# Transformer block with adaLN, differential attention and top-two expert feed-forward

A Trainium2 kernel in raw Bass, and a series of changes to it. Each change is traced through the code, then its result is given.

The kernel runs 32 batches of 256 rows through attention and routing in one software-pipelined loop, in which each engine's `body` handles several batches at different stages. Static iterations fill and drain the pipeline, and a `Fori` over pairs of batches covers the middle. The routed rows are scattered to DRAM by expert, DVE builds the tables `tile_exp` and `tile_row`, and a ring of eight slots carries tiles of 128 rows through the expert products. A last loop, `final`, adds the two expert results of each row, scales them and adds `xres`. Semaphores order the work: an `Event` turns a batch number and a step into a count, and an engine waits for that count before it reuses or reads a buffer, its own earlier work included.

## The inputs

The reference program's inputs, by name, type and shape:

~~~text
L0_attn_X: float32 [32, 256, 128]
L0_attn_W_q: float32 [256, 128]
L0_attn_W_k: float32 [256, 128]
L0_attn_W_v: float32 [256, 128]
L0_attn_W_o: float32 [128, 256]
L0_attn_lambda_q1: float32 [16, 8]
L0_attn_lambda_k1: float32 [16, 8]
L0_attn_lambda_q2: float32 [16, 8]
L0_attn_lambda_k2: float32 [16, 8]
L0_attn_rms_scale: float32 [16]
L0_ffn_router_w: float32 [8, 128]
L0_ffn_router_b: float32 [8]
L0_ffn_gate_w: float32 [8, 512, 128]
L0_ffn_up_w: float32 [8, 512, 128]
L0_ffn_down_w: float32 [8, 128, 512]
L0_c: float32 [32, 128]
L0_wmod: float32 [128, 768]
~~~

## The kernel

This version passes the check below. Parts that the changes do not touch are left out, as marked.

~~~python
import concourse.bass as bass
from concourse import mybir
from contextlib import ExitStack
import numpy as np
F32 = mybir.dt.float32
BF16 = mybir.dt.bfloat16
I32 = mybir.dt.int32
U32 = mybir.dt.uint32
ALU = mybir.AluOpType
ACT = mybir.ActivationFunctionType
AX = mybir.AxisListType
P = 128
NB, SEQ, DIM = 32, 256, 128
NH, DH = 16, 8
NT = SEQ // P
NE, FF = 8, 512
FCH = FF // P
TILES = NB * NT
HU = NH // 2
EPS = 1e-5
LAMBDA_INIT = 0.8
SCALE = DH ** -0.5
NEG = -1e30
SLOTS = 6
HALF_ROWS = SLOTS * DH
QK_ROWS = 2 * HALF_ROWS
MAX_ROWS = 2 * 3
ALL_ROWS = QK_ROWS + MAX_ROWS
Q_SLOTS = (0, 0, 0, 1, 1, 2)
K_RUNS = ((0, 3), (3, 2), (5, 1))
VW = 32
ROUTED = 2 * NB * SEQ
REGION = NB * SEQ + P
RING = 8
FFN_TILES = -(-(ROUTED // P + NE - 1) // RING) * RING
LAST_PADS = FFN_TILES - ROUTED // P + 1
SORTED_ROWS = NE * REGION + LAST_PADS * P
RW = DIM + 2
SKIPPED = 1 << 20
BANK = 512
PAIRS = NH // 2
NBANKS = 3 * PAIRS
SETUP_LAM, SETUP_SILU, SETUP_ROWS, SETUP_DONE = 6, 9, 19, 21
ROUTE_DIFF, ROUTE_BOTH, ROUTE_ROWS, ROUTE_STEPS = 6, 9, 15, 17
NEWTON = 12
class Batch:
    def __init__(self, pair, c):
        self.pair_reg, self.c = pair, c
        self.static = pair is None
        self.n = c if pair is None else pair * 2 + c
        self.par = c % 2
        self.half = c // 2 if pair is None else pair + c // 2
    def plus(self, d):
        return Batch(self.pair_reg, self.c + d)
class Event:
    def __init__(self, sem, per=1):
        self.sem, self.per = sem, per
    def at(self, b, k=None):
        return b.n * self.per + (self.per if k is None else k)
def wait(eng, event, b, k=None):
    if b.static and (b.c < 0 or event.at(b, k) <= 0):
        return
    assert b.c * event.per + (event.per if k is None else k) > 0
    eng.wait_ge(event.sem, event.at(b, k))
def wait_half(eng, event, b):
    if b.static and b.c < 0:
        return
    assert b.c >= 0
    eng.wait_ge(event.sem, (b.half + 1) * event.per)
def adaln_block(nc, x, w_qk, w_v, w_o, lambdas, rms_col, router_w, router_b, gate_w, up_w, down_w,
                c_t, w_mod, ident, mask_q, before, iota, ramp, pair_no, tile_no, filler, out):
    ctx = ExitStack()
    with ctx:
        def sb(name, shape, dt=F32):
            return ctx.enter_context(nc.sbuf_tensor(name, shape, dt))
        def ps(name, shape, dt=F32):
            return ctx.enter_context(nc.psum_tensor(name, shape, dt))
        def sem(name):
            return ctx.enter_context(nc.semaphore(name))
        def ev(name, per=1):
            return Event(sem(name), per)
        def dram(name, shape, dt=F32):
            return nc.dram_tensor(name, shape, dt, kind="Internal").ap()
# ... lines 84 to 137 left out
        NV = NT * NH + 2 * NT
# ... lines 139 to 189 left out
        stats1 = ev("stats1", NT + NT)
        xn_ready = ev("xn_ready", NT)
        xt_ps = ev("xt_ps")
        ht_ready = ev("ht_ready")
# ... lines 194 to 198 left out
        NSAVE = SLOTS + 3
        parts_saved = ev("parts_saved", 16 * NSAVE)
        NLOAD = 1 + 2 * len(K_RUNS)
# ... lines 202 to 217 left out
        rec_step = ev("rec_step", 8)
        on2_ready = ev("on2_ready", 4)
        o_ready = ev("o_ready")
        osq_ready = ev("osq_ready")
        rms_sum = ev("rms_sum")
        newton = sem("newton")
        on_ready = ev("on_ready")
        ont_ps = ev("ont_ps")
        ont_ready = ev("ont_ready")
# ... lines 227 to 229 left out
        stats2 = ev("stats2", NT + NT)
        xn2_ready = ev("xn2_ready", NT)
        h2_step = ev("h2_step", 2)
        h2_copied = ev("h2_copied")
# ... lines 234 to 238 left out
        rank_ps = ev("rank_ps")
        scattered = [ev(f"scattered{i}", 64) for i in range(2)]
        tables = sem("tables")
        filled = sem("filled")
# ... lines 243 to 248 left out
        hid_ready = sem("hid_ready")
        hid_t_ps = sem("hid_t_ps")
        hid_t_ready = sem("hid_t_ready")
        down_ps = sem("down_ps")
        rows_ready = sem("rows_ready")
        pairs_stored = [sem(f"pairs_stored{r}") for r in range(RING)]
        fin_loaded = [ev(f"fin_loaded{i}", 48) for i in range(2)]
        fin_step = ev("fin_step", 3)
        fin_stored = [ev(f"fin_stored{i}", 16) for i in range(2)]
        block = ctx.enter_context(nc.Block())
        CONSTS = 20
        LEAD, TAIL = 4, 3
        FIRST_FULL, LAST_FULL = TAIL + 1, NB - 1 - LEAD
        LOOPED = (LAST_FULL - FIRST_FULL + 1) // 2 * 2
        def iterations(eng, body):
            for i in range(-LEAD, FIRST_FULL):
                body(Batch(None, i))
            base = FIRST_FULL
            with eng.Fori(0, LOOPED // 2) as pair:
                body(Batch(pair, base))
                body(Batch(pair, base + 1))
            for i in range(base + LOOPED, NB + TAIL):
                body(Batch(None, i))
        def settle(eng):
            eng.sem_inc(waits_met, 1)
        def active(b):
            return not b.static or 0 <= b.c < NB
        MISC0 = [(ht_ready, 1, 2), (r_ready, 1, 2), (r_ready, 2, 2), (on2_ready, 3, -1),
                 (v_ready, 1, 1), (on2_ready, 1, 0)]
        MISC1 = [(ont_ready, 1, -2), (nmt_ready, 2, 0), (attn_scaled, 1, -2), (h2t_ready, 1, -3),
                 (route, 1, -3), (on2_ready, 4, -1), (route, ROUTE_STEPS, -3), (nmt_ready, 1, 1),
                 (on2_ready, 2, 0)]
        def mix_free(pe, i, bank, turn):
            readers = (MISC0, MISC1)[bank]
            for back in range(1, 4 * len(readers)):
                event, k, d = readers[(turn - back) % len(readers)]
                b = i.plus(d + (turn - back) // len(readers))
                if active(b):
                    wait(pe, event, b, k)
                    return
                if b.static and b.c < 0 and back > 3 * len(readers):
                    return
        pool_f = kt[:].rearrange("p a t h k -> p (a t h k)").bitcast(F32)
# ... lines 292 to 304 left out
        rows_out, at = carve(at, RING, DIM)
        assert at <= 4 * 2 * HU * SEQ // 2
        p_gate = p_exp[:, 0:2, :]
        p_up = p_max
# ... lines 309 to 312 left out
        NF = 2 * NT * DIM
# ... lines 314 to 316 left out
        class Tile:
            def __init__(self, reg, c):
                self.static = reg is None
                self.reg, self.c = reg, c
                self.n = c if reg is None else reg * RING + c
                self.slot = c % RING
                self.turn = c // RING if reg is None else reg + c // RING
            def plus(self, d):
                return Tile(self.reg, self.c + d)
        def t_active(j):
            return not j.static or 0 <= j.c < FFN_TILES
        def t_wait(eng, s, j, per=1, k=None):
            v = j.n * per + (per if k is None else k)
            if j.static and (j.c < 0 or v <= 0):
                return
            eng.wait_ge(s, v)
        def tiles(eng, body):
            for c in range(-1, RING):
                body(Tile(None, c))
            with eng.Fori(1, FFN_TILES // RING - 1) as reg:
                for c in range(RING):
                    body(Tile(reg, c))
            for c in range(FFN_TILES - RING, FFN_TILES + 2):
                body(Tile(None, c))
        TABLE_STEPS = 17
        def ffn_sp(sp):
            sp.wait_ge(tables, 1)
            for e in range(NE):
                start = sp.value_load(endi[0:1, e:e + 1], min_val=0, max_val=SORTED_ROWS - LAST_PADS * P)
                if e < NE - 1:
                    sp.dma_start(rows_sorted[bass.ds(start, P), :], fill[:, :]).then_inc(filled, 16)
                else:
                    sp.dma_start(rows_sorted[bass.ds(start, LAST_PADS * P), :].rearrange("(m p) r -> p m r", p=P),
                                 fill[:].unsqueeze(1).to_broadcast([P, LAST_PADS, RW])).then_inc(filled, 16)
            sp.wait_ge(tables, TABLE_STEPS)
            sp.wait_ge(filled, 16 * NE)
            for i in range(2):
                sp.wait_ge(scattered[i].sem, scattered[i].per * NB // 2)
            sp.wait_ge(pv_done.sem, PAIRS * NB)
            def load(j):
                if not t_active(j):
                    return
                if not (j.static and j.c < RING):
                    sp.wait_ge(pairs_stored[j.slot], 16 * j.turn)
                row = sp.value_load(tile_row[0:1, bass.ds(j.n, 1)], min_val=0, max_val=SORTED_ROWS - P)
                sp.dma_start(rows_in[:, j.slot, :], rows_sorted[bass.ds(row, P), :]).then_inc(rows_loaded[j.slot], 16)
            for c in range(RING):
                load(Tile(None, c))
            with sp.Fori(1, FFN_TILES // RING) as reg:
                for c in range(RING):
                    load(Tile(reg, c))
            for r in range(RING):
                sp.wait_ge(pairs_stored[r], 16 * (FFN_TILES // RING))
            def final(b):
                wait(sp, fin_step, b.plus(-2))
                for j in range(2):
                    sp.dma_start(fin_in[:, b.par, j, :].rearrange("p (t c) -> p t c", t=NT),
                                 pair_out[bass.ds(b.n * SEQ + j * NB * SEQ, SEQ), :].rearrange("(t p) c -> p t c", p=P)
                                 ).then_inc(fin_loaded[b.par].sem, 16)
                sp.dma_start(fin_gb[:, b.par, :], mod_rows[bass.ds(b.n, 1), 3 * DIM:4 * DIM].to_broadcast([P, DIM])
                             ).then_inc(fin_loaded[b.par].sem, 16)
            for c in range(2):
                final(Batch(None, c))
            with sp.Fori(0, NB // 2 - 1) as pair:
                for c in range(2):
                    final(Batch(pair, c + 2))
        def ffn_products(pe):
            pe.wait_ge(ffn_w_loaded, 48)
            pe.wait_ge(tables, TABLE_STEPS)
            def body(j):
                j1, jt, jd = j.plus(1), j.plus(-1), j.plus(-2)
                if t_active(j1):
                    pe.wait_ge(rows_loaded[j1.slot], 16 * (j1.turn + 1))
                    t_wait(pe, row_t_ready, j1.plus(-1))
                    nc.tensor.transpose(p_row_t, rows_in[:, j1.slot, 0:DIM], idf[:]).then_inc(row_t_ps, 1)
                if t_active(j):
                    w0 = pe.value_load(tile_exp[0:1, bass.ds(j.n, 1)], min_val=0, max_val=(NE - 1) * FF)
                    t_wait(pe, row_t_ready, j)
                    t_wait(pe, gate_done, j.plus(-2))
                    nc.tensor.matmul(p_gate[:, j.c % 2, :], rows_t[:, j.c % 2, :], wg[:, bass.ds(w0, FF)],
                                     start=True, stop=True).then_inc(gate_ps, 1)
                    t_wait(pe, hid_ready, j.plus(-2))
                    nc.tensor.matmul(p_up[:, j.c % 2, :], rows_t[:, j.c % 2, :], wu[:, bass.ds(w0, FF)],
                                     start=True, stop=True).then_inc(up_ps, 1)
                if t_active(jt):
                    t_wait(pe, hid_ready, jt)
                    t_wait(pe, hid_t_ready, jt.plus(-2))
                    for f in range(FCH):
                        m = nc.tensor.transpose(p_hid_t[:, jt.c % 2, f * P:(f + 1) * P], hid[:, jt.c % 2, f * P:(f + 1) * P], idf[:])
                    m.then_inc(hid_t_ps, 1)
                if t_active(jd):
                    w0 = pe.value_load(tile_exp[0:1, bass.ds(jd.n, 1)], min_val=0, max_val=(NE - 1) * FF)
                    t_wait(pe, hid_t_ready, jd)
                    t_wait(pe, rows_ready, jd.plus(-1))
                    for f in range(FCH):
                        m = nc.tensor.matmul(p_down, hid_t[:, jd.c % 2, f * P:(f + 1) * P],
                                             wd[:, bass.ds(w0 + f * P, P)], start=(f == 0), stop=(f == FCH - 1))
                    m.then_inc(down_ps, 1)
            tiles(pe, body)
        def ffn_activations(act):
            def body(j):
                jd = j.plus(-2)
                if t_active(j):
                    t_wait(act, gate_ps, j)
                    t_wait(act, hid_ready, j.plus(-2))
                    nc.scalar.activation(act_g[:, j.c % 2, :], p_gate[:, j.c % 2, :], ACT.Silu).then_inc(gate_done, 1)
                if t_active(jd):
                    t_wait(act, down_ps, jd)
                    if not (jd.static and jd.c < RING):
                        act.wait_ge(pairs_stored[jd.slot], 16 * jd.turn)
                    nc.scalar.activation(rows_out[:, jd.slot, :], p_down, ACT.Copy,
                                         scale=rows_in[:, jd.slot, DIM + 1:DIM + 2]).then_inc(rows_ready, 1)
            tiles(act, body)
            def final(b):
                wait(act, fin_step, b)
                act.dma_start(out[bass.ds(b.n, 1)].rearrange("a (t p) c -> p (a t) c", p=P),
                              fin_out[:, b.par, :].rearrange("p (t c) -> p t c", t=NT)).then_inc(fin_stored[b.par].sem, 16)
            for c in range(2):
                final(Batch(None, c))
            with act.Fori(0, NB // 2 - 1) as pair:
                for c in range(2):
                    final(Batch(pair, c + 2))
            for i in range(2):
                act.wait_ge(fin_stored[i].sem, 16 * NB // 2)
        def ffn_vector(dve):
            V = nc.vector
            count = [0]
            def step(ins):
                count[0] += 1
                ins.then_inc(tables, 1)
                dve.wait_ge(tables, count[0])
            dve.wait_ge(route.sem, ROUTE_STEPS * NB)
            step(V.tensor_copy(endi[:], carry[:]))
            step(V.tensor_tensor(ends[:], carry[:], posm_ramp[:], ALU.subtract))
            step(V.tensor_scalar(ntil[:].bitcast(I32), ends[:], float(P - 1), None, ALU.add))
            step(V.tensor_scalar(ntil[:].bitcast(I32), ntil[:].bitcast(I32), P.bit_length() - 1, None, ALU.logical_shift_right))
            step(V.tensor_copy(first[:], ntil[:].bitcast(I32)))
            step(V.tensor_scalar(jump[:], first[:], -float(P), float(REGION), ALU.mult, ALU.add))
            for e in range(1, NE - 1):
                step(V.tensor_tensor(first[:, e:e + 1], first[:, e:e + 1], first[:, e - 1:e], ALU.add))
            ge = pool_f[:, 0:FFN_TILES * (NE - 1)].rearrange("p (j e) -> p j e", e=NE - 1)
            sums = pool_f[:, FFN_TILES * NE:FFN_TILES * (NE + 1)]
            dve.wait_ge(pv_done.sem, PAIRS * NB)
            step(V.tensor_tensor(ge, tileno[:].unsqueeze(2).to_broadcast([P, FFN_TILES, NE - 1]),
                                 first[:, 0:NE - 1].unsqueeze(1).to_broadcast([P, FFN_TILES, NE - 1]), ALU.is_ge))
            step(V.reduce_sum(sums, ge, AX.X))
            V.tensor_scalar(tile_exp[:], sums, float(FF), None, ALU.mult)
            step(V.tensor_tensor(ge, ge, jump[:, 0:NE - 1].unsqueeze(1).to_broadcast([P, FFN_TILES, NE - 1]), ALU.mult))
            step(V.reduce_sum(sums, ge, AX.X))
            step(V.scalar_tensor_tensor(tile_row[:], tileno[:], float(P), sums, ALU.mult, ALU.add))
            assert count[0] == TABLE_STEPS, count
            def body(j):
                j1, jt = j.plus(1), j.plus(-1)
                if t_active(j1):
                    t_wait(dve, row_t_ps, j1)
                    t_wait(dve, up_ps, j1.plus(-2))
                    V.tensor_copy(rows_t[:, j1.c % 2, :], p_row_t).then_inc(row_t_ready, 1)
                if t_active(j):
                    t_wait(dve, gate_done, j)
                    t_wait(dve, up_ps, j)
                    t_wait(dve, hid_t_ps, j.plus(-2))
                    V.tensor_tensor(hid[:, j.c % 2, :], act_g[:, j.c % 2, :], p_up[:, j.c % 2, :], ALU.mult).then_inc(hid_ready, 1)
                if t_active(jt):
                    t_wait(dve, hid_t_ps, jt)
                    t_wait(dve, down_ps, jt.plus(-2))
                    V.tensor_copy(hid_t[:, jt.c % 2, :], p_hid_t[:, jt.c % 2, :]).then_inc(hid_t_ready, 1)
            tiles(dve, body)
            def final(b):
                wait_half(dve, fin_loaded[b.par], b)
                if not (b.static and b.c < 2):
                    wait_half(dve, fin_stored[b.par], b.plus(-2))
                fo = fin_out[:, b.par, :].rearrange("p (t c) -> p t c", t=NT)
                V.tensor_tensor(fin_out[:, b.par, :], fin_in[:, b.par, 0, :], fin_in[:, b.par, 1, :], ALU.add).then_inc(fin_step.sem, 1)
                wait(dve, fin_step, b, 1)
                V.tensor_tensor(fo, fo, fin_gb[:, b.par, :].unsqueeze(1).to_broadcast([P, NT, DIM]), ALU.mult).then_inc(fin_step.sem, 1)
                wait(dve, fin_step, b, 2)
                V.tensor_tensor(fin_out[:, b.par, :], fin_out[:, b.par, :], xres[:, bass.ds(b.n * SEQ, SEQ)], ALU.add).then_inc(fin_step.sem, 1)
            for c in range(2):
                final(Batch(None, c))
            with dve.Fori(0, NB // 2 - 1) as pair:
                for c in range(2):
                    final(Batch(pair, c + 2))
        def ffn_pool(pool):
            def store(j):
                t_wait(pool, rows_ready, j)
                settle(pool)
                nc.gpsimd.indirect_dma_start(pair_out, bass.IndirectOffsetOnAxis(rows_in[:, j.slot, DIM:DIM + 1].bitcast(U32), 0),
                                             rows_out[:, j.slot, :], None, bounds_check=ROUTED - 1, oob_is_err=False
                                             ).then_inc(pairs_stored[j.slot], 16)
            for c in range(RING):
                store(Tile(None, c))
            with pool.Fori(1, FFN_TILES // RING) as reg:
                for c in range(RING):
                    store(Tile(reg, c))
# ... lines 511 to 525 left out
            def body(i):
                b = i.plus(4)
                if active(b):
                    wait(sp, stats1, b.plus(-2), 1)
                    sp.dma_start(xres[:, bass.ds(b.n * SEQ, SEQ)].rearrange("p (t c) -> p t c", t=NT),
                                 x[bass.ds(b.n, 1)].rearrange("a (t p) c -> p (a t) c", p=P)
                                 ).then_inc(x_loaded[b.par].sem, 16)
                b = i.plus(-1)
                if active(b):
                    wait(sp, h2_step, b.plus(-2))
                    sp.dma_start(mods[:, b.par, :, :],
                                 mod_rows[bass.ds(b.n, 1), 0:3 * DIM].rearrange("a (j c) -> a j c", j=3)
                                 .to_broadcast([P, 3, DIM])).then_inc(mods_loaded[b.par].sem, 16)
                b = i.plus(1)
                if active(b):
                    load_unit(b, 1)
                b = i
                if active(b):
                    move_max(b, 1)
                b = i.plus(2)
                if active(b):
                    wait(sp, l_ready, b)
                    for s, part in enumerate(Q_SLOTS):
                        buf = (part_h, part_m, part_l)[part]
                        sp.dma_start(q_parts[bass.ds(b.n, 1), :, s, :, :, :].rearrange("a t d h k -> (a d h) t k"),
                                     buf[:, 0, :].rearrange("p (t k) -> p t k", t=2)
                                     ).then_inc(parts_saved.sem, 16)
                    for part, buf in enumerate((part_h, part_m, part_l)):
                        sp.dma_start(k_parts[bass.ds(b.n, 1), :, part, :, :, :].rearrange("a t d h k -> (a d h) t k"),
                                     buf[:, 1, :].rearrange("p (t k) -> p t k", t=2)
                                     ).then_inc(parts_saved.sem, 16)
                    wait(sp, parts_saved, b)
                    load_unit(b, 0)
                b = i.plus(1)
                if active(b):
                    move_max(b, 0)
# ... lines 562 to 585 left out
        def _(pe):
# ... lines 587 to 595 left out
            def scores_for_max(b, h, n, rows):
# ... lines 597 to 600 left out
                if n >= 2:
                    wait(pe, max_done, b, n - 1)
                else:
                    wait(pe, max_done, b.plus(-1), NBANKS - 1 + n)
                if rows == 1:
# ... lines 606 to 640 left out
            def outputs(b, g):
# ... lines 642 to 644 left out
                if g % 2 == 0:
                    wait(pe, ot_ready, b, g // 2) if g else wait(pe, ot_ready, b.plus(-1))
                for tile in range(NT):
                    n = SEQ if tile == 0 else P
# ... lines 649 to 676 left out
            def body(i):
                bA, bV, b1, b2, bC, bW, bR = (i.plus(d) for d in (2, 1, 1, 0, -1, -2, -3))
                for s in range(NH):
# ... lines 680 to 694 left out
                    if s == 0 and active(bA):
                        mix_free(pe, i, 0, 0)
                        wait(pe, xn_ready, bA)
                        for tile in range(NT):
                            m = nc.tensor.transpose(p_mix[:, 0, tile * P:(tile + 1) * P], xn[:, tile, :], idf[:])
                        m.then_inc(xt_ps.sem, 1)
                    if s == 0 and active(bW):
                        mix_free(pe, i, 1, 0)
                        wait(pe, on_ready, bW)
                        for half in range(2):
                            for tile in range(NT):
# ... lines 706 to 768 left out
        def _(act):
# ... lines 770 to 780 left out
            def exp_bank(b, n):
                g, k = n // 3, n % 3
                wait(act, exp_ps, b, n + 1)
                if k == 0:
                    wait(act, pv_done, b, g - 1) if g >= 2 else wait(act, pv_done, b.plus(-1), PAIRS - 1 + g)
                nc.scalar.activation(probs[:, g % 2, k, :], p_exp[:, k, :], ACT.Exp, scale=SCALE).then_inc(exp_done.sem, 1)
            def copy_max(b, w):
# ... lines 788 to 798 left out
            def body(i):
                bA, bV, b1, b2, bC, bW, bR = (i.plus(d) for d in (2, 1, 1, 0, -1, -2, -3))
                for s in range(NH):
                    if active(b2):
                        exp_bank(b2, s + s // 2)
                        if s % 2:
                            exp_bank(b2, s + s // 2 + 1)
                    if s == 0 and active(bA):
                        wait(act, xt_ps, bA)
                        wait(act, v_ps, bA.plus(-2))
                        nc.scalar.activation(ht[:, bA.par, :], p_mix[:, 0, 0:SEQ], ACT.Identity,
                                             bias=sa_t[:, bass.ds(bA.n, 1)], scale=ca_t[:, bass.ds(bA.n, 1)]
                                             ).then_inc(ht_ready.sem, 1)
                    if s == 0 and active(bW):
                        wait(act, ont_ps, bW)
                        nc.scalar.copy(ont[:].rearrange("p a k -> p (a k)"), p_mix[:, 1, :]).then_inc(ont_ready.sem, 1)
                    if s in (6, 10, 14) and active(b2):
                        copy_outputs(b2, (s - 6) // 4)
                    if s == 2 and active(bC):
                        copy_outputs(bC, 3)
                    if s == 1 and active(bA):
                        high_part(bA, 0)
                    if s == 1 and active(b2):
                        copy_max(b2, 1)
                    if s == 2 and active(bA):
                        middle_part(bA, 0)
                    if s == 3 and active(bA):
                        high_part(bA, 1)
                    if s == 3 and active(bR):
                        wait(act, h2t_ps, bR)
                        nc.scalar.copy(h2t[:], p_mix[:, 1, 0:SEQ]).then_inc(h2t_ready.sem, 1)
                    if s == 4 and active(bA):
                        middle_part(bA, 1)
                    if s == 6 and active(bR):
                        wait(act, route, bR, ROUTE_DIFF)
                        nc.scalar.activation(gexp[:], gdiff[:], ACT.Exp).then_inc(gexp_ready.sem, 1)
                    if s == 5 and active(bR):
                        wait(act, h2_step, bR)
                        nc.scalar.copy(h2[:, bR.par, 1, :, 0:DIM], h2[:, bR.par, 0, :, 0:DIM]).then_inc(h2_copied.sem, 1)
                    if s == 8 and active(bV):
                        wait(act, v_ps, bV)
                        wait(act, pv_done, bV.plus(-2))
                        nc.scalar.copy(v[:, bV.par, :, :, 0:2 * DH].rearrange("p t h d -> p (t h) d"),
                                       p_mix[:, 0, :].rearrange("p (j d) -> p j d", d=2 * DH)).then_inc(v_ready.sem, 1)
                    if s == 9 and active(b1):
                        copy_max(b1, 0)
# ... lines 845 to 847 left out
        def _(dve):
            count = [0]
            def step(ins):
                count[0] += 1
                ins.then_inc(setup_v, 1)
                dve.wait_ge(setup_v, count[0])
            V = nc.vector
            V.memset(kt[:].rearrange("p a t h k -> p (a t h k)").bitcast(U32), 0)
# ... lines 856 to 878 left out
            step(last)
            assert count[0] == SETUP_LAM
            dve.wait_ge(setup_a, 1)
            step(V.tensor_scalar(silu_t[:, 0, :], silu_t[:, 0, :], 1.0, None, ALU.add))
            step(V.reciprocal(silu_t[:, 1, :], silu_t[:, 0, :]))
            step(V.tensor_tensor(silu_t[:, 2, :], silu_t[:, 1, :], ct[:], ALU.mult))
            assert count[0] == SETUP_SILU
            dve.wait_ge(setup_t, 1)
            V.tensor_copy(sa_t[:], p_mix[:, 0, 0:NB])
# ... lines 888 to 890 left out
            for dst, src in ((0, p_max[0:NB, 0, 0:DIM]), (3, p_max[0:NB, 1, DIM:2 * DIM])):
# ... lines 892 to 895 left out
                step(V.tensor_tensor(mrow[:, dst, :], mtmp[:, 0, :], mtmp[:, 1, :], ALU.mult))
            assert count[0] == SETUP_ROWS
            dve.wait_ge(setup_a, 2)
            step(V.tensor_tensor(neg_lam[:], lams[:, 1, :], lams[:, 0, :], ALU.subtract))
            step(V.tensor_scalar(neg_lam[:], neg_lam[:], -LAMBDA_INIT, None, ALU.add))
            assert count[0] == SETUP_DONE
            def take_max(b, h, n, rows):
                w, h8, bank = h // HU, h % HU, n % 2
# ... lines 904 to 906 left out
                if rows == 1:
                    m = V.reduce_max(mx[:, w, 1, :, h8:h8 + 1].rearrange("p t o -> p (t o)"),
                                     p_max[:, bank, :].rearrange("p (t k) -> p t k", t=2), AX.X)
                else:
                    m = V.reduce_max(mx[:, w, 0, :, h8 - 1:h8 + 1],
                                     p_max[:, bank, :].rearrange("p (t h k) -> p t h k", t=2, h=2), AX.X)
# ... lines 913 to 921 left out
                V.tensor_copy(nm[:, w, :, 1, :], mrest[:]).then_inc(nm_step.sem, 1)
                wait(dve, nm_step, b, 4 * w + 3)
                V.tensor_tensor(nm[:, w, :, 2, :], mrest[:], nm[:, w, :, 1, :], ALU.subtract).then_inc(nm_step.sem, 1)
            def rest_part(b, j):
                wait(dve, h_ready, b, j + 1)
                wait(dve, l_ready, b.plus(-1), j + 1)
                V.tensor_tensor(rest[:, j, :], p_mix[:, 0, :], part_h[:, j, :], ALU.subtract).then_inc(r_ready.sem, 1)
            def normalise(b, w, tile, bank):
                k = 2 * w + tile
                wait(dve, ot_ps, b, k + 1)
                src = p_mix[:, bank, :].rearrange("p (h t d) -> p h t d", t=2, d=VW)
                r3 = rec[:].rearrange("p (h t) -> p h t", t=2)
                wait(dve, on2_ready, b, k) if k else wait(dve, on2_ready, b.plus(-1))
                V.reciprocal(r3, src[:, :, :, 2 * DH]).then_inc(rec_step.sem, 1)
                wait(dve, rec_step, b, 2 * k + 1)
                V.tensor_tensor(r3[:, :, 1], r3[:, :, 1], neg_lam[:, w * HU:(w + 1) * HU], ALU.mult).then_inc(rec_step.sem, 1)
                wait(dve, rec_step, b, 2 * k + 2)
                wait(dve, o_ready, b.plus(-1))
                V.tensor_tensor(on2[:, tile, w * HU:(w + 1) * HU].rearrange("p h t d -> p (h t) d"),
                                p_mix[:, bank, :].rearrange("p (j d) -> p j d", d=VW)[:, :, 0:2 * DH],
                                rec[:].unsqueeze(2).to_broadcast([P, 2 * HU, 2 * DH]), ALU.mult).then_inc(on2_ready.sem, 1)
            def layer_stats(b, which, event, mv, k0):
                for tile in range(NT):
                    V.bn_stats(stats[:, which, tile, :], xres[:, bass.ds(b.n * SEQ + tile * DIM, DIM)]).then_inc(event.sem, 1)
                for tile in range(NT):
                    wait(dve, event, b, tile + 1)
                    settle(dve)
                    V.bn_aggr(mv[:, tile, :], stats[:, which, tile, :]).then_inc(event.sem, 1)
            def inverse_roots(i):
                done = NEWTON * (i.n + LEAD)
                k = [0]
                def link(ins):
                    k[0] += 1
                    ins.then_inc(newton, 1)
                    dve.wait_ge(newton, done + k[0])
                V.tensor_scalar(var[:, 0:NT * NH], rms_ss[:], 1.0 / (2 * DH), EPS, ALU.mult, ALU.add)
                V.tensor_scalar(var[:, NT * NH:NT * NH + NT], mv1[:, :, 1], EPS, None, ALU.add)
                link(V.tensor_scalar(var[:, NT * NH + NT:NV], mv2[:, :, 1], EPS, None, ALU.add))
                link(V.tensor_scalar(nt1[:].bitcast(I32), var[:].bitcast(I32), 1, None, ALU.logical_shift_right))
                link(V.tensor_scalar(rstd[:].bitcast(I32), nt1[:].bitcast(I32), -1.0, float(0x5F3759DF), ALU.mult, ALU.add))
                for _ in range(3):
                    link(V.tensor_tensor(nt1[:], rstd[:], rstd[:], ALU.mult))
                    link(V.scalar_tensor_tensor(nt2[:], nt1[:], -0.5, var[:], ALU.mult, ALU.mult))
                    link(V.scalar_tensor_tensor(rstd[:], nt2[:], 1.5, rstd[:], ALU.add, ALU.mult))
                assert k[0] == NEWTON
            def body(i):
                bL, bA, bV, b1, b2, bC, bW, bR = (i.plus(d) for d in (3, 2, 1, 1, 0, -1, -2, -3))
                for s in range(NH):
                    n = s + s // 2
# ... lines 971 to 992 left out
                    if s == 5 and active(bR):
# ... lines 994 to 1013 left out
                        V.tensor_tensor(both[:], chosen[:, 0:NT, :], chosen[:, NT:2 * NT, :], ALU.add).then_inc(route.sem, 1)
                    if s == 6 and active(bC):
                        normalise(bC, 1, 0, 0)
                    if s == 7 and active(bC):
                        normalise(bC, 1, 1, 1)
                    if s == 8 and active(b1):
                        minus_max(b1, 0)
                    if s == 8 and active(bR):
# ... lines 1022 to 1026 left out
                        wait(dve, route, bR, 10)
                        for j in range(2):
                            ins = V.tensor_tensor(posm[:, j * NT:(j + 1) * NT, :], chosen[:, j * NT:(j + 1) * NT, :], pos[:], ALU.mult)
                        ins.then_inc(route.sem, 1)
                        wait(dve, route, bR, 11)
                        hrow = h2[:, bR.par].rearrange("p j t r -> p (j t) r")
                        V.reciprocal(hrow[:, 0:NT, DIM + 1], gden[:]).then_inc(route.sem, 1)
                        wait(dve, route, bR, 12)
                        V.reduce_sum(posf[:], posm[:], AX.X).then_inc(route.sem, 1)
                        wait(dve, route, bR, 14)
                        V.tensor_tensor(hrow[:, NT:2 * NT, DIM + 1], hrow[:, 0:NT, DIM + 1], gexp[:], ALU.mult)
                        V.tensor_copy(hrow[:, :, DIM].bitcast(I32), pairno[:])
                        V.tensor_copy(idx[:, bR.par, :], posf[:]).then_inc(route.sem, 1)
                        V.tensor_tensor(carry[:], carry[:], p_mix[:, 1, 2 * NE:3 * NE], ALU.add).then_inc(route.sem, 1)
                        wait(dve, route, bR, 15)
                        V.tensor_scalar(pairno[:], pairno[:], float(SEQ), None, ALU.add).then_inc(route.sem, 1)
                    if s == 9 and active(bL):
                        wait_half(dve, x_loaded[bL.par], bL)
                        settle(dve)
                        layer_stats(bL, 0, stats1, mv1, 0)
                    if s == 10 and active(bC):
                        wait(dve, osq_ready, bC)
                        V.reduce_sum(rms_ss[:], osq[:], AX.X).then_inc(rms_sum.sem, 1)
                    if s == 11:
                        if active(bC):
                            wait(dve, rms_sum, bC)
                        if active(bL):
                            wait(dve, stats1, bL)
                        if active(bW):
                            wait(dve, stats2, bW)
                        wait(dve, on_ready, bC.plus(-1)) if active(bC.plus(-1)) else None
                        wait(dve, xn_ready, bL.plus(-1)) if active(bL.plus(-1)) else None
                        wait(dve, xn2_ready, bW.plus(-1)) if active(bW.plus(-1)) else None
                        inverse_roots(i)
                    if s == 12 and active(bL):
                        wait(dve, xt_ps, bL.plus(-1))
                        for tile in range(NT):
                            c = NT * NH + tile
                            V.tensor_scalar(xn[:, tile, :], xres[:, bass.ds(bL.n * SEQ + tile * DIM, DIM)],
                                            mv1[:, tile, 0:1], rstd[:, c:c + 1], ALU.subtract, ALU.mult).then_inc(xn_ready.sem, 1)
                    if s == 12 and active(bW):
                        if not (bW.static and bW.c < 2):
                            wait_half(dve, scattered[bW.par], bW.plus(-2))
                        wait(dve, h2t_ps, bW.plus(-2))
                        for tile in range(NT):
                            c = NT * NH + NT + tile
                            V.tensor_scalar(h2[:, bW.par, 0, tile, 0:DIM], xres[:, bass.ds(bW.n * SEQ + tile * DIM, DIM)],
                                            mv2[:, tile, 0:1], rstd[:, c:c + 1], ALU.subtract, ALU.mult).then_inc(xn2_ready.sem, 1)
                    if s == 13 and active(bC):
                        wait(dve, ont_ps, bC.plus(-1))
                        V.tensor_tensor(on_tok[:].rearrange("p t (h d) -> p (t h) d", d=2 * DH), o[:],
                                        rstd[:, 0:NT * NH].unsqueeze(2).to_broadcast([P, NT * NH, 2 * DH]),
                                        ALU.mult).then_inc(on_ready.sem, 1)
                    if s == 14 and active(b2):
                        normalise(b2, 0, 0, 0)
# ... lines 1082 to 1086 left out
        def _(pool):
            G = nc.gpsimd
            zero = G.to_reg(0.0)
            def mask_bank(b, n):
# ... lines 1091 to 1093 left out
                blocks = (probs[:, g % 2, k, :].rearrange("p (t k) -> p t k", t=2)[:, :, 0:P] if k < 2
                          else probs[:, g % 2, k, :].rearrange("p (t k) -> p t k", t=4))
                G.affine_select(out=blocks, in_=blocks, compare_op=ALU.is_ge, fill=zero, base=0,
                                pattern=[[0, 2 if k < 2 else 4], [1, P]], channel_multiplier=-1).then_inc(masked.sem, 1)
            def low_part(b, j):
                wait(pool, m_ready, b, j + 1)
                wait(pool, parts_saved, b.plus(-1))
                G.tensor_tensor(part_l[:, j, :], rest[:, j, :], part_m[:, j, :], ALU.subtract).then_inc(l_ready.sem, 1)
            def body(i):
                bA, b2, bC, bW, bR = (i.plus(d) for d in (2, 0, -1, -2, -3))
                for s in range(NH):
                    if active(b2):
                        mask_bank(b2, s + s // 2)
                        if s % 2:
                            mask_bank(b2, s + s // 2 + 1)
                    if s == 3 and active(bA):
                        low_part(bA, 0)
                    if s == 5 and active(bA):
                        low_part(bA, 1)
                    if s == 8 and active(bC):
                        wait(pool, on2_ready, bC)
                        wait(pool, on_ready, bC.plus(-1))
                        a = on2[:].rearrange("p a h t d -> p (a h) t d")
                        G.tensor_tensor(o[:], a[:, :, 0, :], a[:, :, 1, :], ALU.add).then_inc(o_ready.sem, 1)
                        wait(pool, o_ready, bC)
                        wait(pool, rms_sum, bC.plus(-1))
                        G.tensor_tensor(osq[:], o[:], o[:], ALU.mult).then_inc(osq_ready.sem, 1)
                    if s in (9, 10, 11, 12) and active(bR):
                        k = s - 9
                        if k == 0:
                            wait(pool, route, bR, ROUTE_ROWS)
                            wait(pool, h2_copied, bR)
                            settle(pool)
                        G.indirect_dma_start(rows_sorted, bass.IndirectOffsetOnAxis(idx[:, bR.par, k:k + 1].bitcast(U32), 0),
                                             h2[:, bR.par, k // NT, k % NT, :], None).then_inc(scattered[bR.par].sem, 16)
                    if s == 13 and active(bW):
                        wait(pool, xn2_ready, bW)
                        wait_half(pool, mods_loaded[bW.par], bW)
                        hb = h2[:, bW.par, 0, :, 0:DIM]
                        G.tensor_tensor(hb, hb, mods[:, bW.par, 1:2, :].to_broadcast([P, NT, DIM]), ALU.mult).then_inc(h2_step.sem, 1)
                        wait(pool, h2_step, bW, 1)
                        G.tensor_tensor(hb, hb, mods[:, bW.par, 2:3, :].to_broadcast([P, NT, DIM]), ALU.add).then_inc(h2_step.sem, 1)
            iterations(pool, body)
            ffn_pool(pool)
def kernel(L0_attn_X, L0_attn_W_q, L0_attn_W_k, L0_attn_W_v, L0_attn_W_o, L0_attn_lambda_q1, L0_attn_lambda_k1,
           L0_attn_lambda_q2, L0_attn_lambda_k2, L0_attn_rms_scale, L0_ffn_router_w, L0_ffn_router_b, L0_ffn_gate_w,
           L0_ffn_up_w, L0_ffn_down_w, L0_c, L0_wmod):
    import concourse.bacc as bacc
    from concourse.bass_utils import run_bass_kernel_spmd
    def lay(a):
        return np.ascontiguousarray(np.asarray(a))
    def halves(w):
        return lay(w).reshape(NH, 2, DH, DIM).transpose(3, 1, 2, 0).reshape(DIM, 2, DH * NH)
    def up_layout(w):
        return lay(w).transpose(2, 0, 1).reshape(DIM, NE * FF)
# ... lines 1149 to 1151 left out
    arrays = {
# ... lines 1153 to 1158 left out
        "rms_col": lay(np.tile(lay(L0_attn_rms_scale), P // (2 * DH)).reshape(P, 1)),
# ... lines 1160 to 1176 left out
    args = {n: nc.dram_tensor(f"in_{n}", a.shape, mybir.dt.from_np(a.dtype), kind="ExternalInput").ap()
            for n, a in arrays.items()}
    out = nc.dram_tensor("out_dram", (NB, SEQ, DIM), F32, kind="ExternalOutput").ap()
# ... lines 1180 to 1183 left out
~~~

## The check

Each version is built for the chip and then run in the instruction-level simulator with its race detector on. The run must end, and the outputs must be finite and agree with the reference within bounds. A version can fail by a data race (a PSUM bank conflict among them), a semaphore race, a deadlock, NaN or inf, wrong values, a read of memory that it has not written, or a refusal by the build. The simulator fills memory that was never written with NaN and refuses most reads of bytes that still belong to an earlier tile.

## Change 1, to the kernel above

~~~diff
--- before.py
+++ after.py
@@ -60,12 +60,10 @@
 def wait(eng, event, b, k=None):
     if b.static and (b.c < 0 or event.at(b, k) <= 0):
         return
-    assert b.c * event.per + (event.per if k is None else k) > 0
     eng.wait_ge(event.sem, event.at(b, k))
 def wait_half(eng, event, b):
     if b.static and b.c < 0:
         return
-    assert b.c >= 0
     eng.wait_ge(event.sem, (b.half + 1) * event.per)
 def adaln_block(nc, x, w_qk, w_v, w_o, lambdas, rms_col, router_w, router_b, gate_w, up_w, down_w,
                 c_t, w_mod, ident, mask_q, before, iota, ramp, pair_no, tile_no, filler, out):
@@ -258,7 +256,7 @@
         block = ctx.enter_context(nc.Block())
         CONSTS = 20
         LEAD, TAIL = 4, 3
-        FIRST_FULL, LAST_FULL = TAIL + 1, NB - 1 - LEAD
+        FIRST_FULL, LAST_FULL = TAIL, NB - 1 - LEAD
         LOOPED = (LAST_FULL - FIRST_FULL + 1) // 2 * 2
         def iterations(eng, body):
             for i in range(-LEAD, FIRST_FULL):
@@ -377,9 +375,9 @@
                              ).then_inc(fin_loaded[b.par].sem, 16)
             for c in range(2):
                 final(Batch(None, c))
-            with sp.Fori(0, NB // 2 - 1) as pair:
+            with sp.Fori(1, NB // 2) as pair:
                 for c in range(2):
-                    final(Batch(pair, c + 2))
+                    final(Batch(pair, c))
         def ffn_products(pe):
             pe.wait_ge(ffn_w_loaded, 48)
             pe.wait_ge(tables, TABLE_STEPS)
@@ -433,9 +431,9 @@
                               fin_out[:, b.par, :].rearrange("p (t c) -> p t c", t=NT)).then_inc(fin_stored[b.par].sem, 16)
             for c in range(2):
                 final(Batch(None, c))
-            with act.Fori(0, NB // 2 - 1) as pair:
+            with act.Fori(1, NB // 2) as pair:
                 for c in range(2):
-                    final(Batch(pair, c + 2))
+                    final(Batch(pair, c))
             for i in range(2):
                 act.wait_ge(fin_stored[i].sem, 16 * NB // 2)
         def ffn_vector(dve):
@@ -493,9 +491,9 @@
                 V.tensor_tensor(fin_out[:, b.par, :], fin_out[:, b.par, :], xres[:, bass.ds(b.n * SEQ, SEQ)], ALU.add).then_inc(fin_step.sem, 1)
             for c in range(2):
                 final(Batch(None, c))
-            with dve.Fori(0, NB // 2 - 1) as pair:
+            with dve.Fori(1, NB // 2) as pair:
                 for c in range(2):
-                    final(Batch(pair, c + 2))
+                    final(Batch(pair, c))
         def ffn_pool(pool):
             def store(j):
                 t_wait(pool, rows_ready, j)
@@ -1036,6 +1034,8 @@
                         wait(dve, route, bR, 14)
                         V.tensor_tensor(hrow[:, NT:2 * NT, DIM + 1], hrow[:, 0:NT, DIM + 1], gexp[:], ALU.mult)
                         V.tensor_copy(hrow[:, :, DIM].bitcast(I32), pairno[:])
+                        if not (bR.static and bR.c < 2):
+                            wait_half(dve, scattered[bR.par], bR.plus(-2))
                         V.tensor_copy(idx[:, bR.par, :], posf[:]).then_inc(route.sem, 1)
                         V.tensor_tensor(carry[:], carry[:], p_mix[:, 1, 2 * NE:3 * NE], ALU.add).then_inc(route.sem, 1)
                         wait(dve, route, bR, 15)
@@ -1054,9 +1054,6 @@
                             wait(dve, stats1, bL)
                         if active(bW):
                             wait(dve, stats2, bW)
-                        wait(dve, on_ready, bC.plus(-1)) if active(bC.plus(-1)) else None
-                        wait(dve, xn_ready, bL.plus(-1)) if active(bL.plus(-1)) else None
-                        wait(dve, xn2_ready, bW.plus(-1)) if active(bW.plus(-1)) else None
                         inverse_roots(i)
                     if s == 12 and active(bL):
                         wait(dve, xt_ps, bL.plus(-1))
~~~

The change starts the batch loop one batch earlier, rewrites the bounds of the `final` loops, drops two asserts, adds a `scattered` wait before the `idx` write, and removes three waits before `inverse_roots`. Two things are to be checked: whether every wait on a batch before the first, at `pair` 0, needs no earlier event, and whether `inverse_roots` overwrites `rstd` only after its earlier readers finish.

`FIRST_FULL` becomes 3 and `LOOPED` stays 24, so the loop covers 3 to 26. At `pair` 0 the first body has `bW.c` 1 and `bR.c` 0. The `scattered` waits on `bW.plus(-2)` and `bR.plus(-2)` have `half` -1 and ask for 0 * 64; `h2t_ps` has n = -1 and also asks for 0. In the second body `bR.plus(-2)` again gives 0. The `final` loops start at `pair` 1, so `b.plus(-2)` is batch 0 or 1: `fin_step` 3 or 6 and `fin_stored` 16, supplied by the static calls.

`rstd` is read by the DVE instructions that write `xn`, `h2` and `on_tok`, at `s == 12` and `s == 13`. In the next iteration `inverse_roots` links a `var` write and the `nt1` write, so DVE waits for `newton` at `done + 1` and `done + 2` before it first writes `rstd`. The Trainium skill's page "PSUM — Partial Sum Buffer" calls this queue strict FIFO and has updates fire on completion. Those counts therefore follow the readers queued ahead, and the 12 links match `NEWTON` in every iteration.

Verdict: it passes the check.

Result: the version passed the check.

## Change 2, on top of change 1

~~~diff
--- before.py
+++ after.py
@@ -336,7 +336,7 @@
                     body(Tile(reg, c))
             for c in range(FFN_TILES - RING, FFN_TILES + 2):
                 body(Tile(None, c))
-        TABLE_STEPS = 17
+        TABLE_STEPS = 16
         def ffn_sp(sp):
             sp.wait_ge(tables, 1)
             for e in range(NE):
@@ -462,7 +462,7 @@
             step(V.tensor_tensor(ge, ge, jump[:, 0:NE - 1].unsqueeze(1).to_broadcast([P, FFN_TILES, NE - 1]), ALU.mult))
             step(V.reduce_sum(sums, ge, AX.X))
             step(V.scalar_tensor_tensor(tile_row[:], tileno[:], float(P), sums, ALU.mult, ALU.add))
-            assert count[0] == TABLE_STEPS, count
+            assert count[0] == TABLE_STEPS + 1, count
             def body(j):
                 j1, jt = j.plus(1), j.plus(-1)
                 if t_active(j1):
~~~

The change lowers `TABLE_STEPS` from 17 to 16, the count of `tables` that `ffn_sp` and `ffn_products` wait for, and makes the assert in `ffn_vector` expect one step more than that. Two things are to be checked: whether the write of `tile_exp` is complete before `ffn_products` loads from it, and whether the write of `tile_row` is complete before `ffn_sp` loads from it.

In `ffn_vector` the `step` calls up to `jump` are six and the `range(1, NE - 1)` loop adds six. Then `ge`, `sums`, the product into `ge`, the second `sums` and `tile_row` are steps 13 to 17. `tile_exp` is written between steps 14 and 15. `ffn_products` waits for 16, and steps 15 and 16 stand behind that write in DVE's strict FIFO queue, so its loads of `tile_exp` are ordered.

The write of `tile_row` raises `tables` from 16 to 17. `ffn_sp` waits for 16, the same count that releases DVE to issue this write. The waits that follow count SP's own fills (`filled`), the scatters of the batch loop (`scattered`) and attention's `pv_done`; none of them counts step 17.

The first eight `load(Tile(None, c))` calls have `j.c < RING` and skip `pairs_stored`, so they reach `sp.value_load(tile_row[0:1, bass.ds(j.n, 1)]` directly. SP reads `tile_row` with nothing ordering it after DVE's write: a data race, in which a stale entry selects the wrong rows.

Verdict: it fails with a data race.

Result: the version failed with a data race.

~~~text
RaceCondition: Single-core race (core 0)
READ(tile_row) without proper synchronization with prior op WRITE(tile_row) which is DVE instruction #3231, but this READ is only synchronized with DVE instructions through #3230.
Prior Instruction I-10929 : DVE TensorScalarPtr wait:S[tables]>=16 out=[dt.int32@tile_row_set:[[136, 128], [1, 136]]] in=[dt.float32@tileno_set:[[136, 128], [1, 136]], 128, dt.float32@kt_set+1088:[[8192, 128], [1, 136]]] op0=AluOpType.mult reverse0=False op1=AluOpType.add reverse1=False apply_transpose=False is_tensor_scalar_addr=False is_scalar_tensor_tensor=True is_tensor_tensor_scan=False negate_second_output=False  update:S[tables]++1
Current Instruction I-851 :  SP TensorLoad wait:S[pv_done]>=256 out=[R[SP_tmp_load_tile_row_850]] in=[dt.int32@tile_row_set:[[136, 1], [1, 1]]] 
~~~

## Change 3, on top of change 1

~~~diff
--- before.py
+++ after.py
@@ -336,7 +336,7 @@
                     body(Tile(reg, c))
             for c in range(FFN_TILES - RING, FFN_TILES + 2):
                 body(Tile(None, c))
-        TABLE_STEPS = 17
+        TABLE_STEPS = 16
         def ffn_sp(sp):
             sp.wait_ge(tables, 1)
             for e in range(NE):
@@ -462,7 +462,7 @@
             step(V.tensor_tensor(ge, ge, jump[:, 0:NE - 1].unsqueeze(1).to_broadcast([P, FFN_TILES, NE - 1]), ALU.mult))
             step(V.reduce_sum(sums, ge, AX.X))
             step(V.scalar_tensor_tensor(tile_row[:], tileno[:], float(P), sums, ALU.mult, ALU.add))
-            assert count[0] == TABLE_STEPS, count
+            assert count[0] == TABLE_STEPS + 1, count
             def body(j):
                 j1, jt = j.plus(1), j.plus(-1)
                 if t_active(j1):
@@ -1054,6 +1054,9 @@
                             wait(dve, stats1, bL)
                         if active(bW):
                             wait(dve, stats2, bW)
+                        wait(dve, on_ready, bC.plus(-1)) if active(bC.plus(-1)) else None
+                        wait(dve, xn_ready, bL.plus(-1)) if active(bL.plus(-1)) else None
+                        wait(dve, xn2_ready, bW.plus(-1)) if active(bW.plus(-1)) else None
                         inverse_roots(i)
                     if s == 12 and active(bL):
                         wait(dve, xt_ps, bL.plus(-1))
~~~

The change lowers `TABLE_STEPS` to 16, makes the assert expect one step more, and puts back the waits on `on_ready`, `xn_ready` and `xn2_ready` before `inverse_roots`. Two things are to be checked: whether `ffn_sp` loads from `tile_row` only after `ffn_vector` has written it, and whether each wait put back asks for a count that instructions ahead of it can reach.

`ffn_vector` makes 17 `step` calls: six through `jump`, six in the `range(1, NE - 1)` loop, then `ge`, `sums`, the product into `ge`, `sums` again and `tile_row`. The relaxed assert accepts 16 + 1. `ffn_sp` waits for `tables` 16, which the second `V.reduce_sum(sums, ge, AX.X)` supplies; DVE itself waits for that 16 before issuing the write of `tile_row`. After it SP waits on `filled`, `scattered` and `pv_done`, which count fills, scatters and attention and not step 17. The static loads of slots 0 to 7 take no `pairs_stored` wait, so their `value_load` of `tile_row` can run while DVE writes it.

The waits put back name `bC.plus(-1)`, `bL.plus(-1)` and `bW.plus(-1)`. `on_ready` counts one per batch and is raised at `s == 13`; `xn_ready` and `xn2_ready` count two and are raised at `s == 12`, all in the preceding iteration of the same DVE stream. Each count is reached, so nothing stalls. These waits belong to the batch loop and do not order SP's load, so the race on `tile_row` remains.

Verdict: it fails with a data race.

Result: the version failed with a data race.

~~~text
RaceCondition: Single-core race (core 0)
READ(tile_row) without proper synchronization with prior op WRITE(tile_row) which is DVE instruction #3231, but this READ is only synchronized with DVE instructions through #3230.
Prior Instruction I-10967 : DVE TensorScalarPtr wait:S[tables]>=16 out=[dt.int32@tile_row_set:[[136, 128], [1, 136]]] in=[dt.float32@tileno_set:[[136, 128], [1, 136]], 128, dt.float32@kt_set+1088:[[8192, 128], [1, 136]]] op0=AluOpType.mult reverse0=False op1=AluOpType.add reverse1=False apply_transpose=False is_tensor_scalar_addr=False is_scalar_tensor_tensor=True is_tensor_tensor_scan=False negate_second_output=False  update:S[tables]++1
Current Instruction I-851 :  SP TensorLoad wait:S[pv_done]>=256 out=[R[SP_tmp_load_tile_row_850]] in=[dt.int32@tile_row_set:[[136, 1], [1, 1]]] 
~~~

## Change 4, on top of change 1

~~~diff
--- before.py
+++ after.py
@@ -336,7 +336,7 @@
                     body(Tile(reg, c))
             for c in range(FFN_TILES - RING, FFN_TILES + 2):
                 body(Tile(None, c))
-        TABLE_STEPS = 17
+        TABLE_STEPS = 16
         def ffn_sp(sp):
             sp.wait_ge(tables, 1)
             for e in range(NE):
@@ -375,9 +375,9 @@
                              ).then_inc(fin_loaded[b.par].sem, 16)
             for c in range(2):
                 final(Batch(None, c))
-            with sp.Fori(1, NB // 2) as pair:
+            with sp.Fori(0, NB // 2 - 1) as pair:
                 for c in range(2):
-                    final(Batch(pair, c))
+                    final(Batch(pair, c + 2))
         def ffn_products(pe):
             pe.wait_ge(ffn_w_loaded, 48)
             pe.wait_ge(tables, TABLE_STEPS)
@@ -431,9 +431,9 @@
                               fin_out[:, b.par, :].rearrange("p (t c) -> p t c", t=NT)).then_inc(fin_stored[b.par].sem, 16)
             for c in range(2):
                 final(Batch(None, c))
-            with act.Fori(1, NB // 2) as pair:
+            with act.Fori(0, NB // 2 - 1) as pair:
                 for c in range(2):
-                    final(Batch(pair, c))
+                    final(Batch(pair, c + 2))
             for i in range(2):
                 act.wait_ge(fin_stored[i].sem, 16 * NB // 2)
         def ffn_vector(dve):
@@ -462,7 +462,7 @@
             step(V.tensor_tensor(ge, ge, jump[:, 0:NE - 1].unsqueeze(1).to_broadcast([P, FFN_TILES, NE - 1]), ALU.mult))
             step(V.reduce_sum(sums, ge, AX.X))
             step(V.scalar_tensor_tensor(tile_row[:], tileno[:], float(P), sums, ALU.mult, ALU.add))
-            assert count[0] == TABLE_STEPS, count
+            assert count[0] == TABLE_STEPS + 1, count
             def body(j):
                 j1, jt = j.plus(1), j.plus(-1)
                 if t_active(j1):
~~~

The change lowers `TABLE_STEPS` to 16, makes the assert expect one step more, and shifts the `final` loops of `ffn_sp` and `ffn_activations` to start at 0 with `c + 2`. Two things are to be checked: whether the three `final` loops agree on batches and on `fin_loaded`, `fin_step` and `fin_stored` counts, and whether `tile_row` is written before `ffn_sp` loads from it.

`final` in `ffn_sp` and `ffn_activations` now takes `Batch(pair, c + 2)` for `pair` 0 to 14, so n = 2 * `pair` + 2 + c runs from 2 to 31. In `ffn_vector` it takes `Batch(pair, c)` for `pair` 1 to 15, again 2 to 31. SP's first looped wait, `fin_step` on `b.plus(-2)`, is batch 0 and asks for 3. DVE's first asks for `fin_loaded` (1 + 1) * 48 = 96, two batches of one parity with three DMAs of 16 each, and for `fin_stored` 16. ACT asks for `fin_step` 3n + 3. The three loops agree.

The 17th `step` in `ffn_vector` writes `tile_row`; the 16th is the second `reduce_sum` into `sums`. With `TABLE_STEPS` 16, SP goes on at the count that only then lets DVE issue the write. SP's waits on `filled`, `scattered` and `pv_done` carry no count from step 17, and `load` skips `pairs_stored` for `j.c < RING`. The first `value_load` of `tile_row` is thus unordered against DVE's write, which is a data race.

Verdict: it fails with a data race.

Result: the version failed with a data race.

~~~text
RaceCondition: Single-core race (core 0)
READ(tile_row) without proper synchronization with prior op WRITE(tile_row) which is DVE instruction #3231, but this READ is only synchronized with DVE instructions through #3230.
Prior Instruction I-10931 : DVE TensorScalarPtr wait:S[tables]>=16 out=[dt.int32@tile_row_set:[[136, 128], [1, 136]]] in=[dt.float32@tileno_set:[[136, 128], [1, 136]], 128, dt.float32@kt_set+1088:[[8192, 128], [1, 136]]] op0=AluOpType.mult reverse0=False op1=AluOpType.add reverse1=False apply_transpose=False is_tensor_scalar_addr=False is_scalar_tensor_tensor=True is_tensor_tensor_scan=False negate_second_output=False  update:S[tables]++1
Current Instruction I-851 :  SP TensorLoad wait:S[pv_done]>=256 out=[R[SP_tmp_load_tile_row_850]] in=[dt.int32@tile_row_set:[[136, 1], [1, 1]]] 
~~~

## Change 5, on top of change 1

~~~diff
--- before.py
+++ after.py
@@ -336,7 +336,7 @@
                     body(Tile(reg, c))
             for c in range(FFN_TILES - RING, FFN_TILES + 2):
                 body(Tile(None, c))
-        TABLE_STEPS = 17
+        TABLE_STEPS = 16
         def ffn_sp(sp):
             sp.wait_ge(tables, 1)
             for e in range(NE):
@@ -462,7 +462,7 @@
             step(V.tensor_tensor(ge, ge, jump[:, 0:NE - 1].unsqueeze(1).to_broadcast([P, FFN_TILES, NE - 1]), ALU.mult))
             step(V.reduce_sum(sums, ge, AX.X))
             step(V.scalar_tensor_tensor(tile_row[:], tileno[:], float(P), sums, ALU.mult, ALU.add))
-            assert count[0] == TABLE_STEPS, count
+            assert count[0] == TABLE_STEPS + 1, count
             def body(j):
                 j1, jt = j.plus(1), j.plus(-1)
                 if t_active(j1):
@@ -929,7 +929,6 @@
                 wait(dve, ot_ps, b, k + 1)
                 src = p_mix[:, bank, :].rearrange("p (h t d) -> p h t d", t=2, d=VW)
                 r3 = rec[:].rearrange("p (h t) -> p h t", t=2)
-                wait(dve, on2_ready, b, k) if k else wait(dve, on2_ready, b.plus(-1))
                 V.reciprocal(r3, src[:, :, :, 2 * DH]).then_inc(rec_step.sem, 1)
                 wait(dve, rec_step, b, 2 * k + 1)
                 V.tensor_tensor(r3[:, :, 1], r3[:, :, 1], neg_lam[:, w * HU:(w + 1) * HU], ALU.mult).then_inc(rec_step.sem, 1)
~~~

The change lowers `TABLE_STEPS` to 16, makes the assert in `ffn_vector` expect one step more, and removes the `on2_ready` wait before the reciprocal in `normalise`. Two things are to be checked: whether the previous `normalise` has finished reading `rec` before the reciprocal overwrites it, and whether every load from `tile_row` in `ffn_sp` is ordered after the instruction that writes it.

Each `normalise` call writes `rec` by `V.reciprocal`, rewrites part of it by the `neg_lam` product (`rec_step` 2k + 2) and reads it in the product into `on2`, which increments only `on2_ready`. After the k = 0 call DVE has waited for `rec_step` 2, a count reached before that read. The k = 1 reciprocal now waits for `ot_ps` 2 alone. In `MISC1` the reader of bank 1 ahead of `(on2_ready, 2, 0)` is `(nmt_ready, 1, 1)`, so PE can raise `ot_ps` to 2 while the k = 0 product still reads `rec`. Queue order alone is not a completion wait, so the overwrite of `rec` races with the read.

There is a second fault. The write of `tile_row` is `step` 17, while `ffn_sp` waits for 16, and its first eight loads skip `pairs_stored`, so they are unordered against it. `ffn_vector` reaches that step only after `dve.wait_ge(route.sem, ROUTE_STEPS * NB)`, 17 * 32 = 544 route steps of all batches. The `rec` overwrite occurs already in batch 0, so the race on `rec` is met first.

Verdict: it fails with a data race.

Result: the version failed with a data race.

~~~text
RaceCondition: Single-core race (core 0)
WRITE(rec) without proper synchronization with prior op READ(rec) which is DVE instruction #204, but this WRITE is only synchronized with DVE instructions through #203.
Prior Instruction I-8543 : DVE TensorTensor wait:S[rec_step]>=2 out=[dt.float32@on2_set:[[1024, 128], [1, 256]]] in=[dt.float32@p_mix_set:[[1024, 128], [32, 16], [1, 16]], dt.float32@rec_set:[[16, 128], [1, 16], [0, 16]]] op=AluOpType.mult  update:S[on2_ready]++1
Current Instruction I-8549 : DVE Reciprocal wait:S[ot_ps]>=2 out=[dt.float32@rec_set:[[16, 128], [1, 16]]] in=[dt.float32@p_mix_set+528:[[1024, 128], [32, 16]]]  update:S[rec_step]++1
~~~
